# A change to a kernel

A Trainium2 kernel in raw Bass. Each change is traced through the code before it is run; then its result is given, and at the end why.

## The inputs

From the reference program:

~~~python
kernel_name = 'mk_decoder_postln_d2_seqx_r8_1e1409'
~~~

The reference program's inputs, by name, type and shape:

~~~text
x: float32 [32, 64, 256]
ctx_2048: float32 [32, 64, 256]
L0_attn_wq: float32 [2048, 256]
L0_attn_wk: float32 [512, 256]
L0_attn_wv: float32 [512, 256]
L0_attn_wo: float32 [256, 2048]
L0_xattn_w_in: float32 [192, 64]
L0_xattn_b_in: float32 [192]
L0_xattn_w_out: float32 [64, 64]
L0_xattn_b_out: float32 [64]
L0_xattn_w_ct: float32 [64, 64]
L0_xattn_b_ct: float32 [64]
L0_ffn_gate_w: float32 [256, 8]
L0_ffn_up_w: float32 [256, 1024]
L0_ffn_down_w: float32 [1024, 256]
L0_ffn_expert_weight: float32 [256, 256]
L0_ffn_ln_gamma: float32 [256]
L0_ffn_ln_beta: float32 [256]
L1_attn_w_qkv: float32 [256, 8192]
L1_attn_w_z: float32 [256, 4096]
L1_attn_w_b: float32 [256, 32]
L1_attn_w_a: float32 [256, 32]
L1_attn_conv_w: float32 [8192, 4]
L1_attn_dt_bias: float32 [32]
L1_attn_a_log: float32 [32]
L1_attn_norm_w: float32 [128]
L1_attn_w_out: float32 [4096, 256]
L1_xattn_gamma: float32 []
L1_ffn_gate_w: float32 [64, 256]
L1_ffn_w_gate: float32 [64, 96, 256]
L1_ffn_w_up: float32 [64, 96, 256]
L1_ffn_w_down: float32 [64, 256, 96]
~~~

## The kernel

This version passes the check below. Parts that the changes do not touch are left out, as marked.

~~~python
import itertools
from contextlib import ExitStack
import concourse.bass as bass
import numpy as np
from concourse import mybir
F32 = mybir.dt.float32
BF16 = mybir.dt.bfloat16
ALU = mybir.AluOpType
ACT = mybir.ActivationFunctionType
AX = mybir.AxisListType
P = 128
D = 256
# ... lines 13 to 15 left out
ROWS = SEQ * NSEQ
TILES = ROWS // P
LN_EPS = 1e-5
class Mem:
    closed = []
    def __init__(self, nc, ctx, stage):
        self.nc, self.ctx, self.stage, self.used = nc, ctx, stage, []
        ctx.callback(self.close)
    def close(self):
# ... lines 25 to 39 left out
class NormSems:
    def __init__(self, m, u):
        self.r, self.st, self.mv, self.var, self.rstd, self.out = (
# ... lines 43 to 52 left out
def norm_rstd(pool, s, mv, var, eps, power, rstd, turn, n):
# ... lines 54 to 56 left out
    for j in range(n):
        pool.wait_ge(s.var, turn * n + j + 1)
        pool.tensor_tensor(rstd[j], var[j], power, ALU.pow).then_inc(s.rstd, 1)
def norm_apply(dve, s, out, r, mv, rstd, turn, n, done=None):
    for j in range(n):
        dve.wait_ge(s.rstd, turn * n + j + 1)
        dve.tensor_scalar(out[j], r[j], mv[j][:, 0:1], rstd[j], ALU.subtract, ALU.mult)\
           .then_inc(done or s.out, 1)
def stage_lightning(nc, src, dst, A):
    H, HKV, DH = 16, 4, P
# ... lines 67 to 79 left out
    with ExitStack() as ctx:
# ... lines 81 to 86 left out
        ident = m.sb("ident", [P, P])
        power, eps = (m.sb(name, [P, 1]) for name in ("power", "eps"))
        U = range(SLOTS)
# ... lines 90 to 103 left out
        rstd = [m.sb(f"rstd{u}", [P, TS]) for u in U]
        bank = [[m.ps(f"bank{u}{k}") for k in range(4)] for u in U]
        BLOCK = 4
        ident_in, turn_in, wv_in, decay_in, wo_in = (m.sem(f"{name}_in") for name in ("ident", "turn", "wv", "decay", "wo"))
# ... lines 108 to 134 left out
        with nc.Block() as block:
            @block.sync
            def _(sp):
# ... lines 138 to 143 left out
                sp.dma_start(ident[:, :], A["ident"]).then_inc(ident_in, 16)
# ... lines 145 to 170 left out
            def _(pe):
                pe.wait_ge(ident_in, 16)
                for turn in range(TURNS):
                    for k, u in steps:
# ... lines 175 to 179 left out
                        if k == 0:
                            pe.wait_ge(x_in[u], turn * 16 + 16)
                            for c in range(DC):
                                for t in range(TS):
                                    last = pe.transpose(b[:, c * N + t * P:c * N + t * P + P],
                                                        x[u][:, t, c * P:c * P + P], ident[:, :])
# ... lines 186 to 253 left out
            def _(dve):
                dve.wait_ge(turn_in, 32)
                half = P // 2
                for turn in range(TURNS):
                    for k, u in steps:
# ... lines 259 to 275 left out
                        elif k == Y0:
# ... lines 277 to 284 left out
                            norm_apply(dve, ln[u], [y[u][:, t, :] for t in range(TS)], rs, mvs,
                                       [rstd[u][:, t:t + 1] for t in range(TS)], turn, TS)
            @block.gpsimd
            def _(pool):
# ... lines 289 to 291 left out
                for turn in range(TURNS):
                    for k, u in steps:
# ... lines 294 to 297 left out
                        elif k == Y0:
                            norm_rstd(pool, ln[u], [mv[u][:, t, :] for t in range(TS)],
                                      [var[u][:, t:t + 1] for t in range(TS)], eps[:, :], power[:, :],
                                      [rstd[u][:, t:t + 1] for t in range(TS)], turn, TS)
class Rows:
    K, E, CAP = 8, 64, 512
    BASE, RANKS = D, D + 4
    WIDTH = RANKS + E // 4
    TOP = 2 * E * CAP
    def __init__(self, m):
        self.row = m.sb("row", [P, TILES, self.WIDTH])
        self.weight = m.sb("weight", [P, TILES, self.E])
# ... lines 310 to 316 left out
def stage_banded(nc, src, ctxt, xc, ident, qd, kd, A, early_weights):
    H, DH, T, PARTS = 16, 8, D, 3
    QB, KB = T // P, T // P
# ... lines 320 to 322 left out
    SLOTS, RING, GROUP, LAG, FIRSTS, BEHIND = 4, 12, 4, 32, 4, 6
    UNITS = TILES * H
    SCALE = float(np.float32(1.0) / np.sqrt(np.float32(DH)))
    plan = {"prepare": -36, "split0": -35, "split1": -33, "split2": -31, "split3": -29, "split4": -27, "spread": -28, "gather": -17, "values": -2, "fetch": -8, "tops": 17, "turn": 21,
            "place": 22, "unload": 53, "sort": 55, "invert": 56, "ratio": 58, "wo": 63, "ct": 66, "close": 67, "store": 70}
    def timeline():
        for g in range(plan["prepare"], UNITS + plan["store"] - H + 1):
# ... lines 330 to 337 left out
            for what, offset in plan.items():
                if (g - offset) % H == 0 and 0 <= (g - offset) // H < TILES:
                    yield what, (g - offset) // H
    def since(n):
        return max(n, 0)
    with ExitStack() as ctx:
# ... lines 344 to 348 left out
        early, loads = [], [(ident[:, :], "ident"), (perm[:, :, :].rearrange("p a c -> p (a c)"), "perm")]
# ... lines 350 to 363 left out
        K = [m.sb(f"K{u}", [FULL, H, T], BF16) for u in range(SLOTS)]
# ... lines 365 to 370 left out
        oraw = [m.sb(f"oraw{u}", [P, 2, T]) for u in range(2)]
# ... lines 372 to 374 left out
        var, rstd = [m.sb(f"var{u}", [P, 1]) for u in range(2)], [m.sb(f"rstd{u}", [P, 1]) for u in range(2)]
        near = [m.ps(f"near{k_}", (P, 1024)) for k_ in range(2)]
        score = [m.ps(f"score{k_}") for k_ in range(2)]
        out, misc = m.ps("out"), m.ps("misc")
        early_in, weights_in, consts, bits_ready = m.sem("early_in"), m.sem("weights_in"), m.sem("consts_ready"), m.sem("bits_ready")
        x_in, first_in = m.sems("x_in", TILES), m.sem("first_in")
# ... lines 381 to 385 left out
        v_filled, v_ready = m.sem("v_filled"), m.sem("v_ready")
# ... lines 387 to 395 left out
        with nc.Block() as block:
            @block.sync
            def _(sp):
# ... lines 399 to 408 left out
                for what, t in timeline():
                    if what == "fetch":
# ... lines 411 to 414 left out
                        if t + 3 < TILES:
# ... lines 416 to 448 left out
            def _(pe):
                pe.wait_ge(early_in, 16 * len(early))
                held = None
                for what, n in timeline():
                    if what == "prepare":
# ... lines 454 to 456 left out
                        pe.matmul(misc[:, 0:T], w["xa_wq"][:, :], x[:, n, :], start=True, stop=True)
                        pe.matmul(misc[:, T:2 * T], w["xa_wk"][:, :], x[:, n, :], start=True, stop=True).then_inc(qk_filled, 1)
                        held = (qk_ready, since(n + 1))
                    elif what == "values":
# ... lines 461 to 465 left out
                        for b in range(KB):
                            cols = slice(b * P, b * P + P)
                            last = pe.matmul(misc[:, cols], x[:, n, cols], w["xa_wv"][:, :], start=True, stop=True)
                        last.then_inc(v_filled, 1)
# ... lines 470 to 487 left out
                    elif what == "turn":
# ... lines 489 to 491 left out
                        for i in range(QB):
                            last = pe.matmul(misc[0:PARTS * H, i * P:i * P + P], toppart[n % 2][:, i, :, :].rearrange("p c j -> p (c j)"),
# ... lines 494 to 525 left out
                    elif what == "sort":
# ... lines 527 to 529 left out
                        for i in range(2):
                            for a in range(2):
                                last = pe.matmul(misc[a * SEQ:a * SEQ + SEQ, (1 - i) * T:(1 - i) * T + T], perm[:, 1 - i, :],
                                                 oraw[n % 2][:, a, :], start=True, stop=True, skip_group_check=True)
                        last.then_inc(sort_filled, 1)
                        held = (o_ready, since(n + 1))
                    elif what == "wo":
# ... lines 537 to 539 left out
                        pe.matmul(misc[:, 0:T], w["xa_wo"][:, :], o[n % 2][:, :], start=True, stop=True).then_inc(wo_filled, 1)
                        held = (z_ready, since(n + 1))
                    elif what == "ct":
# ... lines 543 to 545 left out
                        pe.matmul(misc[:, 0:T], w["xa_wct"][:, :], gated[n % 2][:, :], start=True, stop=True).then_inc(ct_filled, 1)
                        held = (ln[n % 2].r, n // 2 + 1)
            @block.scalar
            def _(act):
# ... lines 550 to 552 left out
                for what, n in timeline():
                    if what == "prepare":
# ... lines 555 to 558 left out
                        act.activation(qk[u][:, 0, :], misc[:, 0:T], ACT.Identity, bias=bq[:, :], scale=SCALE)
                        act.activation(qk[u][:, 1, :], misc[:, T:2 * T], ACT.Identity, bias=bias["xa_bk"][:, :]).then_inc(qk_ready, 1)
                    elif what == "turn":
# ... lines 562 to 564 left out
                        act.copy(topT[n % 2][:, :], misc[0:PARTS * H, 0:T]).then_inc(topT_ready, 1)
# ... lines 566 to 571 left out
                    elif what == "unload":
# ... lines 573 to 575 left out
                        act.copy(oraw[n % 2][:, :, :].rearrange("p a q -> p (a q)"), out[:, :]).then_inc(oraw_ready, 1)
                    elif what == "wo":
# ... lines 578 to 582 left out
                        act.activation(z[n % 2][:, :], misc[:, 0:T], ACT.Relu, bias=bias["xa_bo"][:, :]).then_inc(z_ready, 1)
            @block.vector
            def _(dve):
                dve.wait_ge(weights_in, 16 * len(loads))
                for what, n in timeline():
# ... lines 588 to 597 left out
                    elif what == "values":
                        dve.wait_ge(v_filled, since(n + 1))
# ... lines 600 to 602 left out
                        for b in range(2):
                            dve.tensor_tensor(V[n % SLOTS][:, :, :, :].rearrange("p i (a b g) e -> p b (i a) g e", a=2, b=2)[:, b, :, :, 16 * b:16 * b + DH],
                                              misc[:, 0:T].rearrange("p (k b g d) -> p b k g d", b=2, g=4, d=DH)[:, b, :, :, :],
                                              bv[:, b * 32:b * 32 + 32].rearrange("p (g d) -> p g d", d=DH).unsqueeze(1).broadcast_to([P, 4, 4, DH]),
                                              ALU.add).then_inc(v_ready, 1)
                    elif what == "invert":
                        dve.wait_ge(sort_filled, since(n + 1))
                        dve.reciprocal(rden[u][:, 0:P], misc[:, T:T + P]).then_inc(rden_ready, 1)
                    elif what == "ratio":
                        dve.reciprocal(rden[u][:, P:T], misc[:, T + P:2 * T]).then_inc(rden_ready, 1)
# ... lines 613 to 615 left out
                        dve.tensor_tensor(o[u][:, :], misc[:, 0:T], rden[u][:, :], ALU.mult).then_inc(o_ready, 1)
                    elif what == "close":
                        dve.wait_ge(ct_filled, since(n + 1))
                        dve.scalar_tensor_tensor(out=r[u][:, :], in0=misc[:, 0:T], scalar=bias["xa_bct"][:, :],
                                                 in1=x[:, n, :], op0=ALU.add, op1=ALU.add).then_inc(ln[u].r, 1)
                        norm_stats(dve, ln[u], [r[u][:, :]], [st[u][:, :]], [mv[u][:, :]], waiter[u], n // 2, 1)
                    elif what == "store":
                        norm_apply(dve, ln[u], [x[:, n, :]], [r[u][:, :]], [mv[u][:, :]], [rstd[u][:, :]], n // 2, 1)
            @block.gpsimd
            def _(pool):
# ... lines 626 to 638 left out
                for what, n in timeline():
# ... lines 640 to 648 left out
                    elif what.startswith("split"):
# ... lines 650 to 659 left out
                        else:
                            pool.tensor_tensor(rest[u][:, :, :], left[:, :, :], part[u][:, i, :, :], ALU.subtract).then_inc(split_step, 1)
                        if (n, step) == (0, SPLITS - 1):
                            pool.wait_ge(weights_in, 16 * len(loads))
                            pool.tensor_copy(ident16[:, :], ident[:, :]).then_inc(bits_ready, 1)
                            pool.tensor_copy(band16[:, :], band[:, :]).then_inc(bits_ready, 1)
                        elif (n, step) == (1, SPLITS - 1):
                            prefill()
                    elif what == "tops":
                        pool.wait_ge(top_ready, since(n * H // 2 + H // 2))
                        if since(n - 1) > 0:
                            pool.wait_ge(topT_filled, since(n - 1))
                        left = top[u]
                        for i in range(PARTS):
                            if since(n * SPLITS + 2 * i) > 0:
                                pool.wait_ge(topsplit_step, since(n * SPLITS + 2 * i))
                            pool.tensor_copy(toppart[u][:, :, i, :], left[:, :, :]).then_inc(topsplit_step, 1)
                            if i + 1 < PARTS:
                                pool.wait_ge(topsplit_step, since(n * SPLITS + 2 * i + 1))
                                pool.tensor_tensor(toprest[u][:, :, :], left[:, :, :], toppart[u][:, :, i, :], ALU.subtract).then_inc(topsplit_step, 1)
                                left = toprest[u]
                    elif what == "wo":
                        pool.wait_ge(z_ready, since(n + 1))
                        if since(n - 1) > 0:
                            pool.wait_ge(ct_filled, since(n - 1))
                        pool.tensor_tensor(gated[u][:, :], z[u][:, :], c[:, n, :], ALU.mult).then_inc(gated_ready, 1)
                    elif what == "close":
                        norm_rstd(pool, ln[u], [mv[u][:, :]], [var[u][:, :]], eps[:, :], power[:, :], [rstd[u][:, :]], n // 2, 1)
class Split:
    TILES, PARTS, DH, WIDTH = 2, 3, 8, D
    SHAPE = [P, PARTS, 2, D]
    @classmethod
    def spread(cls, sp, part, qd, kd, u, sem, done, landed):
        for i in range(cls.PARTS):
            sp.wait_ge(sem, done + i + 1)
            for half, scratch, copies in ((0, qd, (i,)), (1, kd, (i, i + cls.PARTS) if i + 1 < cls.PARTS else (i,))):
                for row in copies:
                    sp.dma_start(scratch[u, row * cls.DH:row * cls.DH + cls.DH, :].rearrange("d (j c) -> j d c", c=cls.WIDTH),
                                 part[:, i, half, :]).then_inc(landed, 16)
def stage_cross(nc, xc, qd, kd, rows, xbuf, early_weights, A):
    H, DH, T, PARTS = 16, 8, D, 3
    QB, KB = T // P, T // P
    NEAR, FULL = PARTS * PARTS * DH, PARTS * PARTS * DH + PARTS
    SLOTS, RING, GROUP, LAG, FIRSTS = 4, 8, 4, 32, 8
    UNITS, HELD = TILES * H, Split.TILES
    SCALE = float(np.float32(1.0) / np.sqrt(np.float32(DH)))
    E, CHOSEN = Rows.E, Rows.K
    TOP = Rows.TOP
# ... lines 708 to 717 stand in the diff
                yield "S", g
            if "C" in main and 0 <= g - LAG < UNITS:
                yield "C", g - LAG
            if "V" in main and 0 <= g - LAG - 2 < UNITS and (g - LAG - 2) % GROUP == GROUP - 1:
                yield "V", (g - LAG - 2) // GROUP
            for what, offset in plan.items():
                if (g - offset) % H == 0 and 0 <= (g - offset) // H < TILES + (FLIPPED if what == "mid" else 0):
                    yield what, (g - offset) // H
    def head(n):
        j = n % H
        return j // 8 * 8 + j % 4 * 2 + j // 4 % 2
    def since(n):
        return max(n, 0)
    with ExitStack() as ctx:
        m = Mem(nc, ctx, "cf")
        ident, ident16 = m.sb("ident", [P, P]), m.sb("ident16", [P, P], BF16)
        ones16 = m.sb("ones16", [PARTS * H, T], BF16)
        power, eps, gamma = m.sb("power", [P, 1]), m.sb("eps", [P, 1]), m.sb("gamma", [P, 1])
        gate, triangle, ones = m.sb("gate", [P, DC, E]), m.sb("triangle", [P, P]), m.sb("ones", [P, P])
        queue, dest = m.sb("queue", [P, E]), m.sb("dest", [P, TILES])
        rest = [m.sb(f"rest{u}", [P, 2, T]) for u in PAIR]
        part = [m.sb(f"part{u}", [P, PARTS, 2, T], BF16) for u in PAIR]
        Q = [m.sb(f"Q{u}", [FULL, H, T], BF16) for u in range(SLOTS)]
        K = [m.sb(f"K{u}", [FULL, H, T], BF16) for u in range(SLOTS)]
        V = [m.sb(f"V{u}", [P, KB, H, 32]) for u in range(SLOTS)]
        top, toprest = ([m.sb(f"{n}{u}", [P, QB, H]) for u in PAIR] for n in ("top", "toprest"))
        toppart = [m.sb(f"toppart{u}", [P, QB, PARTS, H], BF16) for u in PAIR]
        topT = [m.sb(f"topT{u}", [PARTS * H, T], BF16) for u in PAIR]
        prob = [m.sb(f"prob{k_}", [P, KB, T]) for k_ in range(RING)]
        oraw, rden = [m.sb(f"oraw{u}", [P, 2, T]) for u in PAIR], [m.sb(f"rden{u}", [P, QB * H]) for u in PAIR]
        oT, r = ([m.sb(f"{n}{u}", [P, T]) for u in PAIR] for n in ("oT", "r"))
        st, mv = [m.sb(f"st{u}", [P, 6]) for u in PAIR], [m.sb(f"mv{u}", [P, 2]) for u in PAIR]
        waiter, var, rstd, shift = ([m.sb(f"{n}{u}", [P, 1]) for u in PAIR] for n in ("waiter", "var", "rstd", "shift"))
        yT = [m.sb(f"yT{u}", [P, DC, P]) for u in PAIR]
        ntop, total, rtotal = ([m.sb(f"{n}{u}", [P, 1]) for u in PAIR] for n in ("ntop", "total", "rtotal"))
        expd, chance, left, mask, before, chosen, spot, address = (
            [m.sb(f"{n}{u}", [P, E]) for u in PAIR] for n in ("expd", "chance", "left", "mask", "before", "chosen", "spot", "address"))
        top8, found = ([m.sb(f"{n}{u}", [P, CHOSEN]) for u in PAIR] for n in ("top8", "found"))
        to = [m.sb(f"to{u}", [P, CHOSEN], mybir.dt.uint32) for u in PAIR]
        near = [m.ps(f"near{k_}", (P, 1024)) for k_ in range(2)]
        score = [m.ps(f"score{k_}") for k_ in range(2)]
        out, misc = m.ps("out"), m.ps("misc")
        weights_in, route_in, consts, bits_ready = m.sem("weights_in"), m.sem("route_in"), m.sem("consts_ready"), m.sem("bits_ready")
        ones_in, ones_ready, v_zeroed, v_ones = m.sem("ones_in"), m.sem("ones_ready"), m.sem("v_zeroed"), m.sem("v_ones")
        first_in = m.sem("first_in")
        spread_in, gather_in, top_in = m.sems("spread_in", 2), m.sems("gather_in", SLOTS), m.sems("top_in", SLOTS)
        cast_ready, sub_ready, topsplit_step = m.sem("cast_ready"), m.sem("sub_ready"), m.sem("topsplit_step")
        v_filled, v_ready = m.sem("v_filled"), m.sem("v_ready")
# ... lines 766 to 781 left out
        with nc.Block() as block:
            @block.sync
            def _(sp):
# ... lines 785 to 798 left out
                for t, name in ((ident, "ident"), (gamma, "gamma")):
                    sp.dma_start(t[:, :], A[name]).then_inc(weights_in, 16)
                for what, t in timeline(SP_PLAN):
# ... lines 802 to 813 left out
                    elif what == "place":
                        s = t % SLOTS
                        if t == TILES - 1:
# ... lines 817 to 819 left out
                for u in PAIR:
                    sp.wait_ge(scattered[u], TILES // 2 * CHOSEN * 16)
            @block.tensor
            def _(pe):
# ... lines 824 to 829 left out
                for what, n in timeline(PE_PLAN, "SCV"):
# ... lines 831 to 848 left out
                            pe.wait_ge(ones_in, SLOTS * 16)
                        if j == 0:
                            pe.wait_ge(top_in[s], t // SLOTS * 16 + 16)
                        if since(n - 1) > 0:
                            pe.wait_ge(prob_ready, since(n - 1))
                        b = score[n % 2]
                        for i in range(KB):
                            last = pe.matmul(b[:, i * T:i * T + T], K[s][:, head(n), i * P:i * P + P], Q[s][:, head(n), :], start=True, stop=True)
                        last.then_inc(score_filled, 1)
                    elif what == "V":
                        t, g = n // GROUP, n % GROUP
                        a = g // 2
                        if g == 0:
                            pe.wait_ge(v_ready, 2 * t + 2)
                            if since(t) > 0:
                                pe.wait_ge(oraw_ready, since(t))
                        pe.wait_ge(prob_ready, since(n * GROUP + GROUP))
                        for i in range(KB):
                            for h in range(GROUP):
                                last = pe.matmul(out[32 * h:32 * h + 32, a * T:a * T + T], V[t % SLOTS][:, i, head(g * GROUP + h), :],
                                                 prob[(n * GROUP + h) % RING][:, i, :], start=g % 2 == 0 and i == 0,
                                                 stop=g % 2 == 1 and i == KB - 1, skip_group_check=True)
                        last.then_inc(out_filled, 1)
                    elif what == "mid":
                        take()
                        if n >= FLIPPED:
                            t = n - FLIPPED
                            pe.wait_ge(ln[t % 2].out, t // 2 + 1)
                            for k in range(DC):
                                last = pe.transpose(misc[:, k * P:k * P + P], rows.row[:, t, k * P:k * P + P], ident[:, :])
                            last.then_inc(yT_filled, 1)
                            held.append((yT_ready, since(t + 1)))
                        if n < TILES:
                            for b in range(KB):
                                last = pe.transpose(misc[:, T + b * P:T + b * P + P], xc[:, n, 1, b * P:b * P + P], ident[:, :])
                            last.then_inc(v_filled, 1)
                            held.append((v_ready, 2 * n + 2))
                    elif what == "turn":
                        if n == 0:
                            pe.wait_ge(bits_ready, 1)
                        pe.wait_ge(topsplit_step, n * SPLITS + SPLITS)
                        take((topT_ready, since(n + 1)))
                        for i in range(QB):
                            last = pe.matmul(misc[0:PARTS * H, i * P:i * P + P], toppart[n % 2][:, i, :, :].rearrange("p c j -> p (c j)"),
                                             ident16[:, :], start=True, stop=True)
                        last.then_inc(topT_filled, 1)
                    elif what == "sort":
                        pe.wait_ge(oraw_ready, since(n + 1))
# ... lines 897 to 904 stand in the diff
                        take((ln[n % 2].r, n // 2 + 1))
                        for i in range(QB):
                            last = pe.transpose(misc[:, i * P:i * P + P], oT[n % 2][:, i * P:i * P + P], ident[:, :])
                        last.then_inc(back_filled, 1)
                    elif what == "logits":
                        if n == 0:
                            pe.wait_ge(route_in, 16 * 4)
                        pe.wait_ge(yT_ready, since(n + 1))
                        take((exp_ready, since(n + 1)))
                        for k in range(DC):
                            last = pe.matmul(misc[:, T:T + E], yT[n % 2][:, k, :], gate[:, k, :], start=k == 0, stop=k == DC - 1)
                        last.then_inc(logits_filled, 1)
                    elif what == "number":
                        if n == 0:
                            pe.wait_ge(seen_blank, 1)
                        pe.wait_ge(mask_ready, since(n + 1))
                        take((spot_ready, since(n + 1)))
                        pe.matmul(misc[:, T + E:T + 2 * E], triangle[:, :], mask[n % 2][:, :], start=True, stop=False)
                        pe.matmul(misc[:, T + E:T + 2 * E], ones[:, :], before[n % 2][:, :], start=False, stop=True).then_inc(pos_filled, 1)
            @block.scalar
            def _(act):
                for what, n in timeline(ACT_PLAN, "C"):
                    u = n % 2
                    if what == "C":
                        act.wait_ge(score_filled, since(n + 1))
                        if since((n - RING) // GROUP + 1) > 0:
                            act.wait_ge(out_filled, since((n - RING) // GROUP + 1))
                        act.activation(prob[n % RING][:, :, :].rearrange("p i k -> p (i k)"), score[n % 2][:, :], ACT.Exp, scale=SCALE)\
                           .then_inc(prob_ready, 1)
                    elif what.startswith("cast"):
                        i = int(what[4:])
                        if n < HELD:
                            continue
                        if i == 0:
                            if n >= HELD + 2:
                                act.wait_ge(spread_in[u], (n - HELD - 2) // 2 * WRITES + WRITES)
                        else:
                            act.wait_ge(sub_ready, (n - HELD) * (PARTS - 1) + i)
                        act.copy(part[u][:, i, :, :], rest[u][:, :, :] if i else xc[:, n, :, :]).then_inc(cast_ready, 1)
                        if n == HELD and i == PARTS - 1:
                            act.wait_ge(ones_ready, 1)
                            for k in range(SLOTS):
                                act.dma_start(K[k][NEAR:FULL, :, :], ones16[:, :]).then_inc(ones_in, 16)
                            act.dma_start(gate[:, :, :], A["moe_gateT"].rearrange("(c p) e -> p c e", p=P)).then_inc(route_in, 16)
# ... lines 949 to 954 stand in the diff
                            if since(t - 1) > 0:
# ... lines 956 to 962 stand in the diff
                            for b in range(2):
                                act.copy(V[n % SLOTS][:, :, :, :].rearrange("p i (a g b) e -> p b (i a) g e", a=2, b=2)[:, b, :, :, 16 * b:16 * b + DH],
                                         misc[:, T:2 * T].rearrange("p (k g b d) -> p b k g d", g=4, b=2, d=DH)[:, b, :, :, :]).then_inc(v_ready, 1)
                    elif what == "turn":
                        act.wait_ge(topT_filled, since(n + 1))
                        if n >= 2:
                            act.wait_ge(top_in[(n - 2) % SLOTS], (n - 2) // SLOTS * 16 + 16)
                        act.copy(topT[u][:, :], misc[0:PARTS * H, 0:T]).then_inc(topT_ready, 1)
                    elif what == "unload":
                        act.wait_ge(out_filled, since(n * GROUP + GROUP))
                        if since(n - 1) > 0:
                            act.wait_ge(sort_filled, since(n - 1))
                        act.copy(oraw[u][:, :, :].rearrange("p a q -> p (a q)"), out[:, :]).then_inc(oraw_ready, 1)
                    elif what == "apply":
                        act.wait_ge(ln[u].r, n // 2 + 1)
                        act.wait_ge(shift_ready, since(n + 1))
                        act.activation(rows.row[:, n, 0:T], r[u][:, :], ACT.Identity, bias=shift[u][:, :], scale=rstd[u][:, :])\
                           .then_inc(ln[u].out, 1)
                    elif what == "exp":
                        act.wait_ge(ntop_ready, since(n + 1))
                        if since(n - 1) > 0:
                            act.wait_ge(chance_ready, since(n - 1))
                        act.activation(expd[u][:, :], misc[:, T:T + E], ACT.Exp, bias=ntop[u][:, :], accum_out=total[u][:, :])\
                           .then_inc(exp_ready, 1)
            @block.vector
            def _(dve):
                dve.wait_ge(weights_in, 16 * 2)
                for what, n in timeline(DVE_PLAN, "S"):
                    u = n % 2
                    count = [n * STEPS]
                    def chained(ins):
                        ins.then_inc(step, 1)
                        count[0] += 1
                        dve.wait_ge(step, count[0])
                    if what == "S":
                        if u:
                            t, j = n // H, head(n - 1)
                            dve.wait_ge(near_filled, since(n + 1))
                            if since((t - 1) * SPLITS) > 0:
                                dve.wait_ge(topsplit_step, since((t - 1) * SPLITS))
                            dve.tensor_reduce(top[t % 2][:, :, j:j + 3:2].rearrange("p i j -> p j i"),
# ... lines 1004 to 1010 stand in the diff
                        if since(n - 1) > 0:
                            dve.wait_ge(back_filled, since(n - 1))
                        dve.tensor_tensor(oT[u][:, :].rearrange("p (h d) -> p h d", d=DH), by_head[:, :, 0:DH],
                                          rden[u][:, :].unsqueeze(2).broadcast_to([P, QB * H, DH]), ALU.mult).then_inc(oT_ready, 1)
                    elif what == "close":
                        dve.wait_ge(back_filled, since(n + 1))
                        if n >= 2:
                            dve.wait_ge(ln[u].out, n // 2)
                        dve.scalar_tensor_tensor(out=r[u][:, :], in0=misc[:, 0:T], scalar=gamma[:, :], in1=xc[:, n, 0, :],
                                                 op0=ALU.mult, op1=ALU.add).then_inc(ln[u].r, 1)
                        norm_stats(dve, ln[u], [r[u][:, :]], [st[u][:, :]], [mv[u][:, :]], waiter[u], n // 2, 1)
                    elif what == "ntop":
                        dve.wait_ge(logits_filled, since(n + 1))
                        dve.tensor_reduce(ntop[u][:, :], misc[:, T:T + E], AX.X, ALU.max, negate=True).then_inc(ntop_ready, 1)
                    elif what == "choose":
                        dve.wait_ge(exp_ready, since(n + 1))
                        chained(dve.reciprocal(rtotal[u][:, :], total[u][:, :]))
                        dve.tensor_scalar(chance[u][:, :], expd[u][:, :], rtotal[u][:, 0:1], None, ALU.mult).then_inc(chance_ready, 1)
                        dve.wait_ge(chance_ready, since(n + 1))
                        dve.max(top8[u][:, :], chance[u][:, :]).then_inc(step, 1)
                        if n == 0:
                            dve.wait_ge(seen_blank, 1)
                        else:
                            if since(n - 1) > 0:
                                dve.wait_ge(pos_filled, since(n - 1))
                        dve.tensor_tensor(before[u][:, :], before[1 - u][:, :], mask[1 - u][:, :], ALU.add).then_inc(step, 1)
                        count[0] += 2
                        dve.wait_ge(step, count[0])
                        chained(dve.match_replace(left[u][:, :], top8[u][:, :], chance[u][:, :], -1.0))
                        dve.tensor_scalar(mask[u][:, :], left[u][:, :], 0.0, None, ALU.is_lt).then_inc(mask_ready, 1)
                        dve.wait_ge(mask_ready, since(n + 1))
                        if n == 0:
                            dve.wait_ge(rows_blank, 2)
                        dve.tensor_tensor_scan(rows.ranks(rows.row[:, n, :])[:, 4 * Rows.RANKS:4 * Rows.RANKS + E], ones[:, 0:E],
                                               mask[u][:, :], 0.0, ALU.mult, ALU.add).then_inc(step, 1)
                    elif what == "number":
                        count[0] += 5
                        if n == 0:
                            dve.wait_ge(route_in, 16 * 4)
                        pos = misc[:, T + E:T + 2 * E]
                        dve.wait_ge(pos_filled, since(n + 1))
                        dve.scalar_tensor_tensor(out=chosen[u][:, :], in0=pos, scalar=float(Rows.CAP), in1=mask[u][:, :],
                                                 op0=ALU.is_lt, op1=ALU.mult).then_inc(step, 1)
                        dve.tensor_tensor(spot[u][:, :], queue[:, :], pos, ALU.subtract).then_inc(spot_ready, 1)
                        count[0] += 1
                        dve.wait_ge(step, count[0])
                        dve.wait_ge(spot_ready, since(n + 1))
                        chained(dve.tensor_tensor(address[u][:, :], spot[u][:, :], chosen[u][:, :], ALU.mult))
# ... lines 1059 to 1063 left out
                        if n >= 2:
                            dve.wait_ge(scattered[u], n // 2 * CHOSEN * 16)
                        dve.tensor_scalar(to[u][:, :], found[u][:, :], -1.0, float(TOP), ALU.mult, ALU.add).then_inc(to_ready, 1)
            @block.gpsimd
            def _(pool):
# ... lines 1069 to 1074 left out
                def prefill():
# ... lines 1076 to 1084 left out
                    pool.tensor_copy(ident16[:, :], ident[:, :]).then_inc(bits_ready, 1)
                    pool.memset(rows.row[:, :, Rows.BASE + 1:Rows.RANKS], 0.0).then_inc(rows_blank, 1)
                for what, n in timeline(POOL_PLAN):
# ... lines 1088 to 1101 left out
                    elif what == "tops":
# ... lines 1103 to 1118 left out
                    elif what == "rstd":
                        norm_rstd(pool, ln[u], [mv[u][:, :]], [var[u][:, :]], eps[:, :], power[:, :], [rstd[u][:, :]], n // 2, 1)
                        pool.wait_ge(ln[u].rstd, n // 2 + 1)
                        pool.tensor_scalar(shift[u][:, :], mv[u][:, 0:1], rstd[u][:, 0:1], -1.0, ALU.mult, ALU.mult).then_inc(shift_ready, 1)
                    elif what.startswith("send"):
# ... lines 1124 to 1129 left out
def stage_moe(nc, xc, dst, qd, kd, xbuf, ytok, A):
    E, K, CAP = Rows.E, Rows.K, Rows.CAP
    QB = CAP // P
    WIDTH = Rows.WIDTH
    U32 = mybir.dt.uint32
    with ExitStack() as outer:
# ... lines 1136 to 1139 left out
        ident, rank = m.sb("ident", [P, P]), m.sb("rank", [P, K])
        weight = m.sb("share", [P, TILES, K])
# ... lines 1142 to 1150 left out
        def early_weights(sp):
            sp.dma_start(ident[:, :], A["ident"]).then_inc(consts_in, 16)
# ... lines 1153 to 1157 left out
        with ExitStack() as ctx:
            m = Mem(nc, ctx, "exp")
            AHEAD, INPUTS, RESULTS = 4, 3, 3
            cur = [[m.sb(f"cur{a}{s}", [P, QB], U32) for s in S] for a in range(AHEAD)]
            SLOTS, RING, SCALED = 7, 4, 2
# ... lines 1163 to 1174 left out
            waiter, var, rstd, shift = ([m.sb(f"{n}{u}", [P, 1]) for u in range(RING)] for n in ("waiter", "var", "rstd", "shift"))
# ... lines 1176 to 1197 left out
            with nc.Block() as block:
                @block.sync
                def _(sp):
# ... lines 1201 to 1227 left out
                    for t in range(TILES + 2):
                        if t + SLOTS < TILES:
# ... lines 1230 to 1235 left out
                    for u in range(RING):
                        sp.wait_ge(stored[u], len(range(u, TILES, RING)) * 16)
                @block.tensor
                def _(pe):
                    def turn_over(i):
                        for s in S:
# ... lines 1242 to 1244 left out
                            for c in range(DC):
                                for b in range(QB):
                                    last = pe.transpose(pxy[s][c][:, b * P:b * P + P], xg[i % INPUTS][s][:, b, c * P:c * P + P], ident[:, :])
# ... lines 1248 to 1279 left out
                    for t in range(TILES):
# ... lines 1281 to 1292 left out
                def _(act):
# ... lines 1294 to 1319 left out
                    def diagonals(t):
# ... lines 1321 to 1323 left out
                        for k in range(TURNED):
                            last = act.mul(diag[t % RING][:, k, :], ident[:, :], weight[:, t, SCALED + k:SCALED + k + 1])
# ... lines 1326 to 1328 left out
                    for t in range(TILES):
                        u = t % RING
                        if t + RING < TILES:
# ... lines 1332 to 1335 left out
                        act.activation(out[u][:, :], part[u][:, :], ACT.Identity, bias=shift[u][:, :], scale=rstd[u][:, :])\
                           .then_inc(ln[u].out, 1)
                @block.vector
                def _(dve):
# ... lines 1340 to 1378 left out
                    dve.wait_ge(weight_ready, TILES)
                    for first in range(0, TILES, 2):
# ... lines 1381 to 1402 left out
                def _(pool):
# ... lines 1404 to 1418 left out
                    for t in range(TILES):
# ... lines 1420 to 1422 left out
                        norm_rstd(pool, ln[u], [mv[u][:, :]], [var[u][:, :]], eps[:, :], power[:, :], [rstd[u][:, :]], t // RING, 1)
                        pool.wait_ge(ln[u].rstd, t // RING + 1)
                        pool.tensor_scalar(shift[u][:, :], mv[u][:, 0:1], rstd[u][:, 0:1], -1.0, ALU.mult, ALU.mult).then_inc(shift_ready, 1)
# ... lines 1426 to 1434 left out
class DeltaState:
    def __init__(self, m):
        self.ident, self.ones = m.sb("ident", [P, P]), m.sb("ones", [P, P])
# ... lines 1438 to 1440 left out
        self.beta, self.gsum = m.sb("beta", [P, TILES, 32]), m.sb("gsum", [P, TILES, 32])
def stage_delta(nc, xc, state, weights, weights_held, scan, xbuf, ytok, qd, kd, A):
    NK, NV, DH, KS = 16, 32, P, 4
# ... lines 1444 to 1447 left out
    S = N // SEQ
# ... lines 1449 to 1452 left out
    with ExitStack() as outer:
        m = Mem(nc, outer, "gd")
        ident, ones, xT, beta, gsum = state.ident, state.ones, state.xT, state.beta, state.gsum
# ... lines 1456 to 1458 left out
        with ExitStack() as ctx:
            m = Mem(nc, ctx, "mlp")
            I, E, RING = 1024, 8, 4
            IC, PAIR, HALF = I // P, range(2), TS // 2
# ... lines 1463 to 1474 left out
            var, rstd, waiter = ([[m.sb(f"{n}{j}{t}", [P, 1]) for t in range(TS)] for j in PAIR] for n in ("var", "rstd", "waiter"))
# ... lines 1476 to 1518 left out
            number = {event: k for k, event in enumerate(fills)}
            def place(event):
                return bank[number[event] % RING]
            def emptied(event):
                k = number[event] - RING
# ... lines 1524 to 1528 left out
            def full(event):
                return number[event] + 1
            Mem.clear(nc)
            with nc.Block() as block:
# ... lines 1533 to 1544 left out
                def _(pe):
                    for event in order():
# ... lines 1547 to 1553 left out
                        if what == "turn":
                            for t in range(TS):
                                last = pe.transpose(b[:, t * P:t * P + P], x[s][:, t, i * P:i * P + P], ident[:, :])
# ... lines 1557 to 1573 left out
                        elif what == "flip":
# ... lines 1575 to 1577 left out
                            for c in range(DC):
                                for t in range(HALF):
                                    last = pe.transpose(pt[i][:, (c * HALF + t) * P:(c * HALF + t) * P + P],
                                                        xc[:, s * TS + i * HALF + t, 0, c * P:c * P + P], ident[:, :])
# ... lines 1582 to 1647 left out
                def _(dve):
# ... lines 1649 to 1653 left out
                    for event in order():
# ... lines 1655 to 1666 left out
                        elif what == "down":
# ... lines 1668 to 1677 left out
                            dve.wait_ge(ln[0].rstd, turn + 1)
                            dve.scalar_tensor_tensor(out=r1[i][:, :], in0=centred[i][:, :], scalar=rstd[0][i][:, :], in1=xb[u][:, i, :],
                                                     op0=ALU.mult, op1=ALU.add).then_inc(ln[1].r, 1)
                            norm_stats(dve, ln[1], [r1[i][:, :]], [st[1][i][:, :]], [mv[1][i][:, :]], waiter[1][i], turn, 1)
                            norm_apply(dve, ln[1], [xc[:, turn, 0, :]], [r1[i][:, :]], [mv[1][i][:, :]], [rstd[1][i][:, :]], turn, 1)
# ... lines 1683 to 1711 left out
                def _(pool):
# ... lines 1713 to 1721 left out
                    for event in order():
# ... lines 1723 to 1734 left out
                        elif what == "down":
                            for j in PAIR:
                                norm_rstd(pool, ln[j], [mv[j][i][:, :]], [var[j][i][:, :]], eps[:, :], power[:, :], [rstd[j][i][:, :]], s * TS + i, 1)
# ... lines 1738 to 1744 left out
        weights_held.close()
        with ExitStack() as ctx:
# ... lines 1747 to 1753 left out
            after = m.sb("after", [P, SEQ])
            join = m.sb("join", [P, LEVELS, SEQ])
            eye, eye16 = m.sb("eye", [P, SEQ]), m.sb("eye16", [P, SEQ], BF16)
            bcur, gcur = m.sb("bcur", [P, REP, TILES]), m.sb("gcur", [P, REP, TILES])
            gi = m.sb("gi", [P, REP, TILES, SEQ])
            ex = m.sb("ex", [P, REP, TILES, SEQ])
# ... lines 1760 to 1781 left out
            U = m.sb("U", [P, 2, REP, TS // 2, DH])
# ... lines 1783 to 1785 left out
            waiter = m.sb("waiter", [P, TILES])
            st, mv = m.sb("st", [P, TILES, 6]), m.sb("mv", [P, TILES, 2])
            var, rstd = m.sb("var", [P, TILES]), m.sb("rstd", [P, TILES])
# ... lines 1789 to 1804 left out
            SPLIT = range(Split.TILES)
# ... lines 1806 to 1837 left out
            RING = len(FILLS)
# ... lines 1839 to 1876 left out
            THIRDS = (slice(0, 6), slice(6, 11), slice(11, TILES))
# ... lines 1878 to 1880 left out
            with nc.Block() as block:
                @block.sync
                def _(sp):
                    def gates(k):
                        rows = scan[bass.ds(k * REP, REP), :].rearrange("h (s t i) -> s h t i", s=2, i=SEQ)
                        for s in range(2):
                            for h in range(REP):
                                sp.dma_start(gi[s * SEQ:s * SEQ + SEQ, h, :, :], rows[s][h].unsqueeze(0).broadcast_to([SEQ, TILES, SEQ]))\
# ... lines 1889 to 1955 left out
                def _(pe):
# ... lines 1957 to 1970 left out
                    def steps():
                        for what, n in events("tensor"):
# ... lines 1973 to 2006 left out
                            elif what in ("KT", "QT"):
                                pe.wait_ge(silued[what[0]], at(n))
                                for t in range(TS):
                                    last = pe.transpose(b[:, t * P:t * P + P], kq[j][:, int(what == "QT"), t * P:t * P + P], ident[:, :])
# ... lines 2011 to 2020 left out
                            elif what in ("VT0", "VT1"):
                                h = int(what[2])
                                pe.wait_ge(silued[f"V{h}"], at(n))
                                for t in range(TS):
                                    last = pe.transpose(b[:, t * P:t * P + P], vu[j][:, h, t * P:t * P + P], ident[:, :])
# ... lines 2026 to 2064 left out
                            elif what in ("OT0", "OT1"):
                                v = int(what[2])
                                pe.wait_ge(og_ready[v], at(n))
                                for block in range(PAIRS // 2):
                                    last = pe.transpose(bu[v][:, block * P:block * P + P], og[:, v, block, :], ident[:, :])
# ... lines 2070 to 2124 left out
                def _(act):
# ... lines 2126 to 2130 left out
                    def steps(planned):
                        for what, n in planned:
# ... lines 2133 to 2189 left out
                            elif what in ("ttc0", "ttc1", "ttc2", "ttc3", "ttc4"):
                                act.wait_ge(tt_filled, at(n, LEVELS, int(what[3]) + 1))
                                act.copy(Tt[:, :, :].rearrange("p q i -> p (q i)"), btt[:, :]).then_inc(tt_ready, 1)
                                if n == ALL - 1 and what == "ttc3":
                                    act.wait_ge(ln.out, Split.TILES)
# ... lines 2195 to 2239 left out
                def _(dve):
# ... lines 2241 to 2247 left out
                    def normed(n):
                        for pair in (2 * n, 2 * n + 1):
                            each = range(2 * pair, 2 * pair + 2)
                            norm_apply(dve, ln, [xc[:, t, 0, :] for t in each], [xc[:, t, 0, :] for t in each], [mv[:, t, :] for t in each],
                                       [rstd[:, t:t + 1] for t in each], pair, 2)
# ... lines 2253 to 2368 left out
                def _(pool):
                    small = [P, TS]
                    def normed(n):
                        for pair in (2 * n, 2 * n + 1):
                            each = range(2 * pair, 2 * pair + 2)
                            norm_rstd(pool, ln, [mv[:, t, :] for t in each], [var[:, t:t + 1] for t in each], eps[:, :], power[:, :],
                                      [rstd[:, t:t + 1] for t in each], pair, 2)
# ... lines 2376 to 2497 left out
def constants():
    c = {"ident": np.eye(P, dtype=np.float32)}
# ... lines 2500 to 2506 left out
    decay = np.where(gap >= 0, np.exp(-lam[:, None, None] * gap), 0).astype(np.float32)
# ... lines 2508 to 2517 left out
    c["after"] = np.tile((i[None, :] > i[:, None]).astype(np.float32), (2, 1))
# ... lines 2519 to 2521 left out
    c["dest_base"] = (128 * np.arange(P)[:, None] + 8 * np.arange(TILES)[None, :] - 1).astype(np.float32)
# ... lines 2523 to 2565 left out
def build(nc, arrays):
# ... lines 2567 to 2576 left out
    with ExitStack() as ctx:
        rows = Mem(nc, ctx, "rows")
        xc = rows.sb("xc", [P, TILES, 2, D])
        with ExitStack() as delta:
# ... lines 2581 to 2583 left out
            stage_banded(nc, x[1], A["ctxt"], xc, state.ident, qd, kd, A, weights.loads(A))
# ... lines 2585 to 2600 left out
~~~

## The check

Each version is built for the chip and then run in the instruction-level simulator with its race detector on. The run must end, and the outputs must be finite and agree with the reference within bounds. A version can fail by a data race, a semaphore race, a deadlock, NaN or inf, wrong values, a read of memory that it has not written, or a refusal by the build. The simulator fills memory that was never written with NaN and refuses most reads of bytes that still belong to an earlier tile.

## Change 1, to the kernel above

~~~diff
--- before.py
+++ after.py
@@ -708,10 +708,10 @@
     PAIR = range(2)
     SP_PLAN = {"spread": -36, "gather": -15, "place": 27}
     PE_PLAN = {"mid": 13, "turn": 25, "sort": 52, "back": 55, "logits": 64, "number": 75}
-    ACT_PLAN = {"cast0": -44, "cast1": -42, "cast2": -40, "mid": 14, "turn": 26, "unload": 50, "apply": 59, "exp": 66}
-    DVE_PLAN = {"ratio": 53, "close": 56, "ntop": 65, "choose": 67, "number": 76}
-    POOL_PLAN = {"sub0": -43, "sub1": -41, "tops": 18, "rstd": 57, **{f"send{k}": 78 + 2 * k for k in range(CHOSEN)}}
-    FLIPPED = 3
+    ACT_PLAN = {"cast0": -44, "cast1": -42, "cast2": -40, "mid": 13, "turn": 25, "unload": 50, "apply": 58, "exp": 65}
+    DVE_PLAN = {"ratio": 52, "close": 55, "ntop": 64, "choose": 66, "number": 75}
+    POOL_PLAN = {"sub0": -43, "sub1": -41, "tops": 18, "rstd": 56, **{f"send{k}": 77 + 2 * k for k in range(CHOSEN)}}
+    FLIPPED, KEPT = 3, H // 2 * (DH + 1)
     def timeline(plan, main=""):
         for g in range(min(0, *plan.values()), UNITS + max(plan.values()) + 1):
             if "S" in main and 0 <= g < UNITS:
@@ -897,8 +897,9 @@
                         take((oT_ready, since(n + 1)))
                         for a in range(2):
                             for i in range(QB):
-                                k = (2 * i + a) * P
-                                last = pe.transpose(misc[:, k:k + P], oraw[n % 2][:, a, i * P:i * P + P], ident[:, :])
+                                k = (2 * i + a) * KEPT
+                                last = pe.matmul(misc[:, k:k + KEPT], oraw[n % 2][:, a, i * P:i * P + P],
+                                                 ident[:, :].rearrange("p (h e) -> p h e", e=2 * DH)[:, :, 0:DH + 1], start=True, stop=True)
                         last.then_inc(sort_filled, 1)
                     elif what == "back":
                         pe.wait_ge(oT_ready, since(n + 1))
@@ -949,6 +950,8 @@
                             for table, name in ((triangle, "triangle"), (queue, "queue_base"), (dest, "dest_base")):
                                 act.dma_start(table[:, :], A[name]).then_inc(route_in, 16)
                     elif what == "mid":
+                        if n < TILES:
+                            act.wait_ge(v_filled, since(n + 1))
                         if n >= FLIPPED:
                             t = n - FLIPPED
                             act.wait_ge(yT_filled, since(t + 1))
@@ -956,7 +959,6 @@
                                 act.wait_ge(logits_filled, since(t - 1))
                             act.copy(yT[t % 2][:, :, :].rearrange("p k r -> p (k r)"), misc[:, 0:T]).then_inc(yT_ready, 1)
                         if n < TILES:
-                            act.wait_ge(v_filled, since(n + 1))
                             act.wait_ge(v_ones, SLOTS)
                             if n >= SLOTS:
                                 act.wait_ge(out_filled, since((n - SLOTS) * GROUP + GROUP))
@@ -1004,7 +1006,7 @@
                                               near[n // 2 % 2][:, :].rearrange("p (a i k) -> p a i k", a=2, i=QB),
                                               AX.X, ALU.max, negate=True).then_inc(top_ready, 1)
                     elif what == "ratio":
-                        by_head = misc[:, :].rearrange("p (h e) -> p h e", e=2 * DH)
+                        by_head = misc[:, 0:4 * KEPT].rearrange("p (h e) -> p h e", e=DH + 1)
                         dve.wait_ge(sort_filled, since(n + 1))
                         dve.reciprocal(rden[u][:, :].unsqueeze(2), by_head[:, :, DH:DH + 1]).then_inc(rden_ready, 1)
                         dve.wait_ge(rden_ready, since(n + 1))
~~~

### Trace

**1. The diff, hunk by hunk.**
- Hunk 1: in `stage_cross`, ACT mid/turn/apply/exp move to 13/25/58/65. DVE ratio/close/ntop/choose/number move to 52/55/64/66/75. Pool rstd moves to 56 and the sends to 77+2k. `KEPT = H // 2 * (DH + 1)` is new.
- Hunk 2: sort uses four `pe.matmul` of width `KEPT` into `misc`, instead of four 128-wide transposes.
- Hunks 3 and 4: ACT's `v_filled` wait moves ahead of the yT copy in "mid".
- Hunk 5: `by_head` views `misc[:, 0:4 * KEPT]` with e = 9.

**2. Numbers of the sort.** H=16 and DH=8, so KEPT = 8·9 = 72. The values of k are (2i+a)·72 = 0, 72, 144, 216, so the writes cover columns 0..287 of `misc`, 1152 bytes of a 2 KiB bank. `ident` viewed "p (h e)" with e=16 has 8 groups, and `0:DH + 1` keeps 9 of each, hence 72 moving columns. The stationary operand is `oraw[n % 2][:, a, i*P:i*P+P]`, 128 by 128. Column h·9+e of the result is oraw row 16h+e, turned.

**3. Do rows 16h+0..8 hold what ratio needs?** V has 32 columns per head. ACT writes `16 * b:16 * b + DH`, and "V" writes out rows `32 * h:32 * h + 32`. Two heads of opposite b thus share 32 rows, with data at 0..7 and 16..23. The denominator was read before at column DH of each 16, so it sits at 8 and 24. Rows 9..15 and 25..31 are dropped from the result.

**4. Index order of `by_head`.** The old view had 512/16 = 32 heads, ordered (2i+a)·8+slot. The new one has 288/9 = 32 in the same order. `rden` is [P, QB*H] = 32 wide, and `by_head[:, :, DH:DH + 1]` is index 8 of 9, the last kept. `by_head[:, :, 0:DH]` feeds the unchanged multiply. Shapes agree, and no unwritten column is read.

**5. Does the matmul bring in anything a transpose would not?** It computes sums with zeros, so a NaN in any row of oraw would spread. Rows 9..15 come from V columns that ACT never writes. The filling lines of `prefill` are left out, but the names `v_zeroed` and `v_ones` are printed, and ACT waits `v_ones` at SLOTS before filling V. Two heads accumulate into the same 32 rows, so the opposite half of each must already be zero. The product with 1.0 plus zeros keeps the value.

**6. Accumulation bits.** Each of the four matmuls has `start=True, stop=True`. Per the Trainium skill's PSUM page, a first matmul clears bits over the bank and leaves data alone. The matmul at k=72 therefore does not damage columns 0..71, and no later matmul adds onto them.

**7. Is the operand legal?** The stationary is fp32 [128,128], the moving is fp32 [128,8,9] with partition in dim 0, and the output is fp32 in one bank at byte offsets 0, 288, 576, 864. The moving size of 72 is under 512. The output is written as two dimensions while the moving operand has three. Element counts agree at 72; whether the builder compares more than the count is not shown. This is the residual risk of a refusal.

**8. Other owners of `misc`.** PE plan offsets mod 16: logits 0, sort 4, back 7, turn 9, number 11, mid 13. Each use runs `take`, whose body is left out but which is paired with `held` entries. Sort holds `oT_ready`, incremented by the last DVE read in ratio. Both reads of `by_head` are earlier on DVE or are that instruction. Back waits `oT_ready` as well.

**9. ACT mid at 13, same slot as PE mid.** PE at trip g=13+16n issues S, C, V and then mid. It transposes into `misc[:, 0:T]`, increments `yT_filled`, then transposes into `T:2T` and increments `v_filled`, with no ACT wait between. ACT at the same g has finished C(g-32) before mid, so PE's C and V waits on `prob_ready` are met. Is there a bank conflict when ACT reads 0:T while PE writes T:2T? With the moved line ACT waits `v_filled` at n+1 before the yT copy. PE matmuls complete in order, so both writes are done. For n = TILES..TILES+2 there is no v part on either side and no `v_filled` wait.
For n=0 only the v part runs: v_filled 1. For n=3 it is v_filled 4 and yT_filled 1. The yT copy waits on neither `v_ready` nor ACT's own later work, so no cycle forms.

**10. Ring of waits around the other moved items, tile n.**
- unload 50: the last V group is at 49+16n. Sort 52 waits `oraw_ready` and the earlier exp, at 65+16(n-1) = 49+16n.
- ratio 52 waits sort 52, and PE reaches it needing only DVE work from earlier trips.
- back 55 waits ratio; close 55 waits back.
- rstd 56 (Pool) follows close; apply 58 waits shift.
- PE mid for t = n is at 13+16(n+3) = 61+16n, after apply 58+16n.
- logits 64, ntop 64, exp 65, choose 66, number 75 on PE and DVE: each waits backward or on the same trip in the direction PE to DVE.
- PE number waits `mask_ready`, from choose at 66.

No edge points forward.

**11. Collisions within an engine.** DVE offsets mod 16 are 4, 7, 0, 2, 11, all distinct. Order choose(n) 66, number(n) 75, choose(n+1) 82 keeps `count` = n·STEPS, then 5, valid. ACT: 4, 6, 8, 13, 9, 2, 10, 1, distinct. Pool sends now land on 13, 15, 1, 3, 5, 7, 9, 11, sharing trips with sub0 (5) and sub1 (7). The subs come first in the dict and wait on casts at 4 and 6. send4 at 85 waits on data from number at 75, ahead of it. The send bodies are left out; their lead over number remains 2, as before.

**12. Buffer reuse after the shift.** `oT` is guarded by `back_filled` n-1 and `r` by `ln[u].out` n//2. `shift` and `rstd` follow close, which waited for the apply of n-2. `expd` and `total` are guarded by `chance_ready` n-1, `yT` by `logits_filled` t-1, and `to` by `scattered[u]`, whose sends for n-2 end at 59+16n, before 75+16n. Turn waits `top_in` of n-2, whose place is at 27+16(n-2). Every guard is a semaphore, not a plan gap.

**13. Loop ends.** The range runs to UNITS + max plan. ACT's last mid is 13+16(TILES+2) = UNITS+45, under UNITS+65. Pool's last send is UNITS+75, under UNITS+91. All trips occur.

**14. Weighing.** No printed line yields a race, a cycle or a wrong index. The riskiest new access is ACT's yT read of `misc` in the same trip as PE's v transposes, closed by the moved `act.wait_ge(v_filled, since(n + 1))`. Second is the 72-column three-dimensional moving operand against a flat output, where the counts match. The forecast is that the version passes.

Verdict before the run: it passes the check (chance of passing: 86 in 100).

### Result

The version passed the check. It also gave the right result on a Trainium2 chip.

## Why change 1 passed

A near version failed with a data race:

~~~text
PsumBankConflict: PSUM bank conflict (core 0): Activation READ(cf_misc) and the earlier PE WRITE(cf_misc) both use PSUM bank 7, partitions 0-31, and nothing orders them: the earlier instruction is PE instruction #26536 and engine Activation is only synchronized with PE instructions through #26534.
Prior Instruction I-55079 :  PE Matmult out=[dt.float32@cf_misc_set+384:[[512, 128], [1, 128]]] in=[dt.float32@cf_ident_set:[[128, 128], [1, 128]], dt.float32@rows_xc_set+1920:[[8192, 128], [1, 128]]] start_tensor_calc=True stop_tensor_calc=True is_transpose=True tile_size=(128, 128) tile_position=(0, 0)  update:S[cf_v_filled]++1
[cut]
~~~

From that version to this one:

~~~diff
--- before.py
+++ after.py
@@ -951,4 +951,6 @@
                                 act.dma_start(table[:, :], A[name]).then_inc(route_in, 16)
                     elif what == "mid":
+                        if n < TILES:
+                            act.wait_ge(v_filled, since(n + 1))
                         if n >= FLIPPED:
                             t = n - FLIPPED
@@ -958,5 +960,4 @@
                             act.copy(yT[t % 2][:, :, :].rearrange("p k r -> p (k r)"), misc[:, 0:T]).then_inc(yT_ready, 1)
                         if n < TILES:
-                            act.wait_ge(v_filled, since(n + 1))
                             act.wait_ge(v_ones, SLOTS)
                             if n >= SLOTS:
~~~

The easiest place to break was ACT's "mid", moved from plan offset 14 to 13, the same trip as PE's "mid". PE writes yT transposes to `misc[:, 0:T]`, increments `yT_filled`, then writes two transposes from `misc[:, T + b * P:...]`; only the last increments `v_filled`. The columns differ but the bank is one, and the Trainium skill's PSUM page says that PE writing and ACT reading one bank and quadrant at once collide.

At 14 the later `v_filled` wait was harmless. ACT's "C" of that trip had already waited on `score_filled` from a PE "C" issued after "mid", and matmuls complete in program order. At 13, "C" comes before "mid" on PE, so that cover is gone.

The near version waited on `yT_filled`, not on `v_filled`, before the copy. Its message fits: ACT is synchronized through #26534, likely the last yT transpose, while #26536 writes offset 384 (T+P, b=1) and updates `cf_v_filled`. The reading instruction is cut; it is likely the yT `act.copy`. The moved `act.wait_ge(v_filled, since(n + 1))` puts both v transposes before that copy.

The narrower sort also holds: four outputs of 72 columns fill 0..287, and the 9-wide `by_head` reads exactly those 32 heads.

The trace in hindsight. The forecast was right. Step 9 decided it: it asked whether ACT's read of 0:T meets PE's write of T:2T in one bank, and closed that with the moved wait, the near version's fault. It did not name what had covered the copy at offset 14, the `score_filled` wait in ACT's "C". Step 8 relied on the omitted body of `take`, and step 5 on the omitted filling of V's spare columns. The result settles step 7's doubt: the builder accepted the three-dimensional moving operand against a flat 72-column output, and the chip gave the right values.

To carry over. When a PSUM reader is moved to the same scheduled trip as its writer, check every write that the producing engine makes to that bank in the trip, including other columns, and find the wait that covers the last one; the old offset may have been covered by an unrelated semaphore.
